# A change to a kernel

A Trainium2 kernel in raw Bass. Each change is traced through the code before it is run; then its result is given, and at the end why.

## The inputs

The reference program's inputs, by name, type and shape:

~~~text
x: float32 [4096, 128]
adj: float32 [4096, 4096]
L0_gnn_d_list: float32 [3, 4096]
L0_gnn_weight: float32 [128, 128]
L0_gnn_filt: float32 [3, 4096]
L0_gnn_bias: float32 [128]
L1_gnn_t: float32 [1]
L1_gnn_alpha: float32 [1]
L1_gnn_W: float32 [128, 128]
L1_gnn_b: float32 [128]
L2_gnn_W1: float32 [128, 128]
L2_gnn_b1: float32 [128]
L2_gnn_W2: float32 [128, 128]
L2_gnn_b2: float32 [128]
L3_gnn_W: float32 [128, 256]
L3_gnn_b: float32 [128]
~~~

## The kernel

This version passes the check below. Parts that the changes do not touch are left out, as marked.

~~~python
from contextlib import ExitStack
import concourse.bass as bass
from concourse import mybir
F32 = mybir.dt.float32
F16 = mybir.dt.float16
BF16 = mybir.dt.bfloat16
U32 = mybir.dt.uint32
ALU = mybir.AluOpType
ACT = mybir.ActivationFunctionType
AXX = mybir.AxisListType.X
P = 128
CHUNK = 512
# ... lines 13 to 42 left out
def gnn_kernel(nc, x, adj, d_list, w0, filt, bias0, alpha, w1, b1, wz, bz, w2, b2, w3, b3, out):
    N, D = x.shape
    JD = d_list.shape[0]
    KT = N // P
    NCH = N // CHUNK
    NAT_UNITS = KT // TPC
# ... lines 49 to 52 left out
    x_dram = [None, nc.dram_tensor("x1_scratch", [N, D], F32).ap(), nc.dram_tensor("x2_scratch", [N, D], F32).ap(),
              nc.dram_tensor("x3_scratch", [N, D], F32).ap()]
    x_dram[0] = x
    y_dram = nc.dram_tensor("y_scratch", [N, D], F32).ap()
    part_dram = nc.dram_tensor("part_scratch", [NCH, P, CHUNK], F32).ap()
    with ExitStack() as ctx:
# ... lines 59 to 62 left out
        def sem(name):
            return ctx.enter_context(nc.semaphore(name))
# ... lines 65 to 88 left out
        zT = yop[0][:, :, :, :].rearrange("p h t f -> p h (t f)")
        def res_rows(half, c0, chunks):
            held = yop[0][:, half, c0 * TPC:(c0 + chunks) * TPC, :].rearrange("p t f -> p (t f)")
            return held.bitcast(F32).rearrange("p (c t f) -> p c t f", c=chunks, t=TPC // 2)
        hT = sb("hT", [P, CHUNK], F32)
        xT = sb("xT", [P, CHUNK], F32)
        t_nat = sb("t_nat", [P, TPC, D], F32)
        xin = sb("xin", [P, TPC, D], F32)
        assert near_end + tile_elems <= region_elems
# ... lines 98 to 103 stand in the diff
        tiles = tiles + [region[:, near_end:near_end + tile_elems].rearrange("p (h n) -> p h n", h=2)]
        assert len(tiles) == TILE_SLOTS
        ident = sb("ident", [P, P], F32)
        w0_sb, wz_sb = (sb(n, [D, D], F32) for n in ("w0_sb", "wz_sb"))
        w2_sb = w0_sb
        wT = sb("wT", [D, 3, D], F32)
        ident16 = wT[:, 0, 0:D // 2].bitcast(BF16)
        bias = {k: sb(f"bias{k}", [P, D], F32) for k in (1, 2, 3)}
        bias[4], bias[5] = bias[2], bias[1]
# ... lines 113 to 122 left out
        dinv = sb("dinv", [P, KT], F32)
        dinv2 = inv_deg
        droot = dinv
        stats = sb("stats", [P, TPC, 6], F32)
        mv = sb("mv", [P, TPC, 2], F32)
        std = sb("std", [P, TPC], F32)
        rstd = sb("rstd", [P, TPC], F32)
# ... lines 130 to 137 left out
        S = bias[3][:, :].rearrange("p (t r) -> p t r", r=TOP)
# ... lines 139 to 143 left out
        pnat = ps("pnat", [P, TPC, D])
        pxT = ps("pxT", [P, CHUNK])
        setup_rows = pnat[:, 0, 0:JD * KT]
        def sq_bank(par):
            return pt[3][:, :].bitcast(BF16)[0:3, par * CHUNK:(par + 1) * CHUNK]
        wide = [acc[0][:, :], acc[1][:, :], pnat[:, :, :].rearrange("p t f -> p (t f)"), pxT[:, :]]
# ... lines 150 to 157 left out
        par_loaded, late_loaded, consts, ident_made = [sem(f"par_loaded{q}") for q in range(2)], sem("late_loaded"), sem("consts"), sem("ident_made")
        x0_loaded = [sem(f"x0_loaded{q}") for q in range(X_PARTS)]
        y0_ready = sem("y0_ready")
        setup_pe, setup_dve = sem("setup_pe"), sem("setup_dve")
        nat_loaded = [sem(f"nat_loaded{s}") for s in range(4)]
        rows_summed_act, rows_summed_dve = sem("rows_summed_act"), sem("rows_summed_dve")
        tr_done, high_done, low_done = sem("tr_done"), sem("high_done"), sem("low_done")
        stage_used = sem("stage_used")
        stage_stored = [[sem(f"stage_stored{s}_{part}") for part in range(len(STORES))] for s in range(2)]
        unit_loaded = [sem(f"unit_loaded{s}") for s in range(UPC)]
# ... lines 168 to 176 stand in the diff
        chain_dve, rows_closed = sem("chain_dve"), sem("rows_closed")
        chain_pool, S_scaled = sem("chain_pool"), sem("S_scaled")
        sq_ready, sqT_full, sqT_ready = sem("sq_ready"), sem("sqT_full"), sem("sqT_ready")
        near_full, near_copied, near_used = sem("near_full"), sem("near_copied"), sem("near_used")
        d2_ready, S_ready, deg_ready, root_ready = sem("d2_ready"), sem("S_ready"), sem("deg_ready"), sem("root_ready")
        dinv_ready, yhi_ready, yw_full, yw_ready = sem("dinv_ready"), sem("yhi_ready"), sem("yw_full"), sem("yw_ready")
        x2_loaded = [sem(f"x2_loaded{b}") for b in range(2)]
        y_stored = [sem(f"y_stored{b}") for b in range(2)]
        tile_loaded = [sem(f"tile_loaded{s}") for s in range(TILE_SLOTS)]
        tile_used = sem("tile_used")
        late_loaded_unit = [sem(f"late_loaded_unit{s}") for s in range(UPC)]
        late_used = sem("late_used")
        res_loaded = sem("res_loaded")
        gath_used, x3_used = sem("gath_used"), sem("x3_used")
        x3_loaded = [sem(f"x3_loaded{t}") for t in range(X3_BUFFERS)]
        gath_loaded = [sem(f"gath_loaded{t}") for t in range(TPC)]
        def nth(passes, p, c):
            return passes.index(p) * NCH + c + 1
        ALL = [0, 1, 2, 3, 4, 5]
        XT = [2, 3, 4, 5]
        XTS = [2, 4, 5]
# ... lines 198 to 203 stand in the diff
                  if KEPT + (u + 1) * UNIT > early_tiles(c)]
        def slot1(c, u):
            return LAST_SLOT1 if (c, u) == (NCH - 1, UPC - 1) else u
        def units1(slot):
            return [unit for unit in UNITS1 if slot1(*unit[:2]) == slot]
        def released1(k):
            c, u = UNITS1[k][:2]
            return (acc_full, nth(ALL, 1, c)) if u == UPC - 1 else (unit_used, used1(k))
        def used1(k):
# ... lines 213 to 220 left out
        def late_released(k):
            if ends_chunk(k):
                return acc_full, nth(ALL, *LATE[k][:2])
            return late_used, sum(1 for before in range(k + 1) if not ends_chunk(before))
        def late_loads(k):
            return LATE_SLOTS[:k + 1].count(LATE_SLOTS[k])
        def each_chunk(eng, body, unrolled=2):
            for c in range(unrolled):
                body(c, c % 2, c // 2)
            with eng.Fori(unrolled // 2, NCH // 2) as pair:
                body(pair * 2, 0, pair)
                body(pair * 2 + 1, 1, pair)
        def first(c):
            return isinstance(c, int) and c == 0
        def rows(t, c):
            return t[bass.ds(c * CHUNK, CHUNK), :].rearrange("(t p) f -> p t f", p=P)
        def per_row(v, c):
            return v[:, bass.ds(c * TPC, TPC)].unsqueeze(2).to_broadcast([P, TPC, D])
        def over_tiles(v):
            return v[:, :].unsqueeze(1).to_broadcast([P, TPC, D])
        PARAM_LOADS = [(t_nat[:, 0, :], w1), (t_nat[:, 1:3, :], w3.rearrange("o (h f) -> o h f", h=2)),
# ... lines 242 to 249 left out
        def _(sp):
            def load_natural(c, par, m):
                for u in range(NAT_UNITS):
                    s = u % 4
                    if not (isinstance(c, int) and c == 0 and u < 4):
                        before = c * NAT_UNITS + (u - 4) + 1
                        sp.wait_ge(tr_done, before * TPC)
                        sp.nop(nofuse=True)
                        sp.wait_ge(rows_summed_dve, before * ROW_PIECES)
                        sp.nop(nofuse=True)
                        sp.wait_ge(rows_summed_act, before * ROW_PIECES)
                    sp.dma_start(nat[s], adj[bass.ds(c * CHUNK, CHUNK), u * CHUNK:(u + 1) * CHUNK]
                                 .rearrange("(t p) k -> p t k", p=P)).then_inc(nat_loaded[s], 16)
                    if first(c) and u < X_PARTS:
# ... lines 264 to 266 left out
            each_chunk(sp, load_natural)
# ... lines 268 to 288 left out
            def stream(p):
                def units(c, par, m):
                    order = range(UPC)
                    if p == 2 and first(c):
                        order = sorted(order, key=lambda u: (UNITS1.index(units1(u)[-1]), u))
                    for u in order:
                        if p == 2 and first(c):
# ... lines 296 to 303 left out
                each_chunk(sp, units)
# ... lines 305 to 329 left out
            sp.wait_ge(yop_ready, nth(YOP, "y", NCH - 1))
# ... lines 331 to 336 left out
        def _(pool):
            pool.memset(ident[:, :], 0.0).then_inc(ident_made, 1)
            pool.memset(ones3[:, :], 0.0).then_inc(ident_made, 1)
            pool.memset(eps_ln[:, :], 1e-5).then_inc(consts, 1)
            pool.memset(eps_d2[:, :], 1e-10).then_inc(consts, 1)
            pool.memset(gath_all[:, :, :, :], 0.0).then_inc(consts, 1)
            pool.wait_ge(ident_made, 2)
            pool.memset(ones3[0:3, :], 1.0).then_inc(consts, 1)
            pool.affine_select(out=ident[:, :], in_=ident[:, :], compare_op=ALU.not_equal, fill=1.0, base=0,
                               pattern=[[-1, P]], channel_multiplier=1).then_inc(ident_made, 1)
            for dst, src in PARAM_LOADS[1::2]:
                pool.dma_start(dst, src).then_inc(par_loaded[1], 16)
            def store_units(c, par, m):
                for u in range(UPC):
                    s = (par * UPC + u) % 2
                    for part, (k0, k1) in enumerate(STORES):
                        pool.wait_ge(low_done, c * KT + KEPT + u * UNIT + k1)
                        pool.nop(nofuse=True)
                        cols = slice(k0 * 2 * CHUNK, k1 * 2 * CHUNK)
# ... lines 356 to 370 stand in the diff
                if c > 2:
# ... lines 372 to 380 stand in the diff
            def load_x2(g):
                pool.dma_start(x2_in[g % 2], rows(x_dram[2], g)).then_inc(x2_loaded[g % 2], 16)
            pool.wait_ge(acc_full, 4 * NCH)
            load_x2(0)
            load_x2(1)
            steps = [0]
            def step(ins):
                steps[0] = steps[0] + 1
                ins.then_inc(chain_pool, 1)
                pool.wait_ge(chain_pool, steps[0])
            def distances(g_tiles, g):
                pool.wait_ge(near_used, (g + 1) * TPC)
                step(nc.gpsimd.tensor_scalar(S[:, g_tiles, :], top8[:, g_tiles, 0:TOP], -2.0 / (Z_SCALE * Z_SCALE), None,
                                             ALU.mult))
                step(nc.gpsimd.tensor_tensor(S[:, g_tiles, :], S[:, g_tiles, :],
                                             sq[:, g_tiles].unsqueeze(2).to_broadcast([P, TPC, TOP]), ALU.add))
                nc.gpsimd.tensor_scalar(S[:, g_tiles, :], S[:, g_tiles, :], 0.0, None, ALU.max).then_inc(d2_ready, 1)
            def degree_sums(g_tiles, g):
                pool.wait_ge(S_ready, 2 * g + 2)
                step(nc.gpsimd.tensor_tensor(droot[:, g_tiles], rs[:, g_tiles], S[:, g_tiles, 0], ALU.add))
                for r in range(1, TOP):
                    last = nc.gpsimd.tensor_tensor(droot[:, g_tiles], droot[:, g_tiles], S[:, g_tiles, r], ALU.add)
                    if r < TOP - 1:
                        step(last)
                last.then_inc(deg_ready, 1)
            def scales(g_tiles, g):
                pool.wait_ge(dinv_ready, g + 1)
                nc.gpsimd.tensor_tensor(S[:, g_tiles, :], S[:, g_tiles, :], dinv2[:, g_tiles].unsqueeze(2)
                                        .to_broadcast([P, TPC, TOP]), ALU.mult).then_inc(S_scaled, 1)
            def low_y(g_tiles, g):
# ... lines 411 to 413 left out
                for t in range(TPC):
                    kt = g * TPC + t
                    last = nc.gpsimd.tensor_scalar(x2[:, t, :], x2[:, t, :], dinv2y[:, kt:kt + 1], None, ALU.mult)
                step(last)
                nc.gpsimd.tensor_tensor(yop[1][:, 1, g_tiles, :], x2, yop[1][:, 0, g_tiles, :], ALU.subtract
                                        ).then_inc(yop_ready, 1)
            for g in range(NCH):
# ... lines 421 to 423 left out
                pool.dma_start(rows(y_dram, g), yw[g % 2]).then_inc(y_stored[g % 2], 16)
                if g + 2 < NCH:
                    pool.wait_ge(yop_ready, nth(YOP, "y", g))
# ... lines 427 to 429 left out
            x2_rows = x_dram[2].rearrange("(c t p) f -> p t c f", p=P, t=TPC)
            for t in range(TPC):
                pool.dma_start(res_rows(t // 2, 0, NCH)[:, :, t % 2, :], x2_rows[:, t, :, :]).then_inc(res_loaded, 16)
            pool.wait_ge(near_used, KT)
            for b in range(2):
                pool.wait_ge(y_stored[b], 16 * NCH // 2)
            for c in range(NCH):
                for t in range(TPC):
                    if c > 0:
                        pool.wait_ge(gath_used, (c - 1) * TPC + t + 1)
                    for r in range(TOP):
                        pool.indirect_dma_start(gath[t][:, r, :], None, y_dram,
# ... lines 442 to 448 stand in the diff
                pool.dma_start(gath[c % X3_BUFFERS], rows(x_dram[3], c)).then_inc(x3_loaded[c % X3_BUFFERS], 16)
        def act_epilogue(act, p, c, par):
            n = nth(ALL, p, c)
            if p in (2, 5):
                act.wait_ge(xT_full, nth(XT, p, c))
                if not (p == 2 and isinstance(c, int) and c == 0):
                    act.wait_ge(nat_full, n - 1)
                act.wait_ge(hT_ready, n - 1)
                turned = late_turn if p == 5 else pxT
                nc.scalar.activation(xT[:, :], turned[:, :], ACT.Copy,
                                     scale=one_alpha[:, 0:1] if p == 2 else 1.0).then_inc(xT_ready, 1)
            if p in (0, 3, 4, 5) or (p == 1 and isinstance(c, int) and c < 2):
                act.wait_ge(acc_full, n)
                if not (p == 0 and isinstance(c, int) and c == 0):
                    act.wait_ge(nat_full, n - 1)
# ... lines 464 to 477 stand in the diff
                act.dma_start(dst, src).then_inc(par_loaded[0], 16)
            act.wait_ge(consts, 3)
            def split_high(c, par, m):
                for kt in range(KT):
                    g = c * KT + kt
                    act.wait_ge(tr_done, g + 1)
                    if kt < KEPT:
                        dst = kept[:, bass.ds(c, 1), kt, 0, :].rearrange("p c n -> p (c n)")
                    else:
                        u = (kt - KEPT) // UNIT
                        s = (par * UPC + u) % 2
                        if (kt - KEPT) % UNIT == 0 and not (isinstance(c, int) and c * UPC + u < 2):
# ... lines 490 to 493 left out
                        for part, (k0, k1) in enumerate(STORES):
                            if (kt - KEPT) % UNIT == k0 and not (isinstance(c, int) and c * UPC + u < 2):
# ... lines 496 to 498 left out
                    if kt % 2 == 1:
# ... lines 500 to 503 left out
                        if kt == 1 and not (isinstance(c, int) and c < 2):
                            act.wait_ge(rows_closed, c - 1)
                        if not (first(c) and u == 0):
                            act.wait_ge(rows_summed_act, n - 1)
                        discard = (xin, xout)[t // 2][:, :, :].rearrange("p t f -> p (t f)").bitcast(BF16)
                        nc.scalar.activation(discard[:, 0:CHUNK], nat[u % 4][:, t, :], ACT.Copy,
                                             accum_out=rs_part[par][:, u, t:t + 1]).then_inc(rows_summed_act, 1)
                    if kt == 7 and not first(c):
                        act_epilogue(act, 0, c - 1, 1 - par)
                    if kt == KT - 1 and not (isinstance(c, int) and c < 2):
                        act.wait_ge(part_full, c - 1)
                        if not isinstance(c, int) or c > 2:
# ... lines 516 to 519 left out
                        act.dma_start(part_dram[bass.ds(c, 1), :, :].rearrange("c p n -> (c p) n"), xT[:, :]
                                      ).then_inc(part_stored, 16)
            each_chunk(act, split_high, 4)
            act_epilogue(act, 0, NCH - 1, 1)
            act.wait_ge(deg_ready, 1)
            nc.scalar.activation(droot[:, :], rs[:, :], ACT.Sqrt).then_inc(root_ready, 1)
            for p in (1, 2):
                each_chunk(act, lambda c, par, m, p=p: act_epilogue(act, p, c, par))
            def copy_squares(c, par):
                act.wait_ge(sqT_full, c + 1)
# ... lines 530 to 535 stand in the diff
                    n = i * NCH + j
                    act.wait_ge(near_full, n + 1)
                    nc.scalar.activation(near[i % 2][:, j * CHUNK:(j + 1) * CHUNK], pt[n % NEAR_BANKS][:, :],
                                         ACT.Copy).then_inc(near_copied, 1)
            for c in range(4):
                third(c, c % 2, c // 2)
            with act.Fori(2, NCH // 2 - 1) as pair:
                third(pair * 2, 0, pair)
                third(pair * 2 + 1, 1, pair)
            third(NCH - 2, 0, NCH // 2 - 1)
# ... lines 546 to 593 left out
                    elif step_of == 2:
                        high_y(g)
                    else:
                        scale_yw(g)
            act.wait_ge(xT_ready, nth(XTS, 4, NCH - 1))
            for c in range(SUMS_AHEAD):
                act_epilogue(act, 4, c, None)
            for c in range(NCH):
                act_finish(act, 4, c)
                if c + SUMS_AHEAD < NCH:
# ... lines 604 to 610 stand in the diff
            def step(ins):
                count[0] = count[0] + 1
                ins.then_inc(chain_dve, 1)
                dve.wait_ge(chain_dve, count[0])
            steps_of = {}
            start_of = {}
            def counted(kind, c, body):
                if isinstance(c, int) and c == 0:
                    start_of[kind] = count[0]
                else:
                    count[0] = c * steps_of[kind] + start_of[kind]
                before = count[0]
                body()
                if isinstance(c, int) and c == 0:
                    steps_of[kind] = count[0] - before
            def close(kind, chunks=NCH):
                count[0] = start_of[kind] + chunks * steps_of[kind]
            def split(p, src, c):
                buf = yop[OPERAND[p + 1]]
# ... lines 630 to 636 stand in the diff
                dve.nop(nofuse=True)
                for t in range(TPC):
                    last = nc.vector.bn_aggr(mv[:, t, :], stats[:, t, :])
# ... lines 640 to 649 stand in the diff
            def residual_bias():
                dve.wait_ge(res_loaded, 16 * TPC)
                for half in range(2):
                    held = res_rows(half, 0, NCH).rearrange("p c t f -> p (c t) f")
                    step(nc.vector.tensor_tensor(held, held, bias[4][:, :].unsqueeze(1).to_broadcast([P, 2 * NCH, D]), ALU.add))
            def residual(c):
                dve.wait_ge(nat_full, nth(ALL, 4, c))
                for t in range(TPC):
                    half, within = divmod(t, TPC // 2)
                    held = res_rows(half, c, 1)[:, 0, within, :]
                    last = nc.vector.scalar_tensor_tensor(held, late_nat[:, t, :],
                                                          dinv2[:, c * TPC + t:c * TPC + t + 1], held, ALU.mult, ALU.add)
                last.then_inc(nat_read, 1)
            def mix_tile(c, t):
                dve.wait_ge(gath_loaded[t], 16 * TOP * (c + 1))
                step(nc.vector.tensor_tensor(gath[t], gath[t], S[:, c * TPC + t, :].unsqueeze(2)
                                             .to_broadcast([P, TOP, D]), ALU.mult))
                nc.vector.tensor_reduce(t_nat[:, t, :], gath[t].rearrange("p r f -> p f r"), AXX, ALU.add
                                        ).then_inc(gath_used, 1)
            def close_mix(c):
                dve.wait_ge(gath_used, (c + 1) * TPC)
                dve.wait_ge(nat_read, nth(ALL, 4, c))
                for half in range(2):
                    tiles_h = slice(half * TPC // 2, (half + 1) * TPC // 2)
                    last = nc.vector.tensor_tensor(t_nat[:, tiles_h, :], t_nat[:, tiles_h, :], res_rows(half, c, 1)[:, 0, :, :],
                                                   ALU.add)
# ... lines 676 to 682 stand in the diff
                    dve.wait_ge(acc_full, n)
                    dve.wait_ge(nat_full, n - 1)
                    nc.vector.scalar_tensor_tensor(hT[:, :], acc[par][:, :], alpha_acc[:, 0:1], xT[:, :], ALU.mult,
                                                   ALU.add).then_inc(hT_ready, 1)
                if p == 1 and not (isinstance(c, int) and c < 2):
                    dve.wait_ge(part_loaded, 16 * (c - 1))
                    dve.wait_ge(acc_full, n)
                    dve.wait_ge(nat_full, n - 1)
                    nc.vector.scalar_tensor_tensor(hT[:, :], acc[par][:, :], 1.0 / (A_SCALE * Y_SCALE[0]), xT[:, :],
# ... lines 692 to 699 stand in the diff
                if p in (2, 3):
                    factor = {2: inv_deg, 3: dinv}[p]
                    nc.vector.tensor_tensor(t_nat[:, :, :], pnat[:, :, :], per_row(factor, c), ALU.mult).then_inc(nat_read, 1)
                    dve.wait_ge(nat_read, n)
                    step(nc.vector.tensor_tensor(t_nat[:, :, :], t_nat[:, :, :], over_tiles(bias[p]), ALU.add))
                if p == 5:
                    nc.vector.tensor_tensor(t_nat[:, :, :], late_nat, over_tiles(bias[5]), ALU.add).then_inc(nat_read, 1)
                    dve.wait_ge(nat_read, n)
                if p == 5:
                    dve.wait_ge(x3_loaded[c % X3_BUFFERS], 16 * (c // X3_BUFFERS + 1))
                    step(nc.vector.scalar_tensor_tensor(t_nat[:, :, :], t_nat[:, :, :], 0.0, gath[c % X3_BUFFERS],
# ... lines 711 to 723 stand in the diff
                                                        ALU.mult, ALU.max))
                    dve.sem_inc(z_ready, 1)
                    step(nc.vector.tensor_tensor(xin[:, :, :], xout[:, :, :], xout[:, :, :], ALU.mult))
                    step(nc.vector.tensor_reduce(sq[:, bass.ds(c * TPC, TPC)], xin[:, :, :], AXX, ALU.add))
                    if not (isinstance(c, int) and c < 2):
                        dve.wait_ge(sqT_full, c - 1)
                    step(nc.vector.tensor_scalar(sq_rest[:, 0:TPC], sq[:, bass.ds(c * TPC, TPC)],
                                                 -0.5 * Z_SCALE * Z_SCALE, None, ALU.mult))
                    for k in range(3):
                        step(nc.vector.tensor_copy(sq_parts[par][:, :, k], sq_rest[:, 0:TPC]))
                        if k < 2:
                            step(nc.vector.tensor_tensor(sq_rest[:, 0:TPC], sq_rest[:, 0:TPC], sq_parts[par][:, :, k],
                                                         ALU.subtract))
                    dve.sem_inc(sq_ready, 1)
                    dve.wait_ge(xT_full, nth(XT, 3, c))
                    zh = zT[:, 0, bass.ds(c * CHUNK, CHUNK)]
                    step(nc.vector.tensor_scalar(zh, pxT[:, :], Z_SCALE, None, ALU.mult))
# ... lines 741 to 752 stand in the diff
                dve.wait_ge(x0_loaded[q], 16)
                step(nc.vector.tensor_scalar(yop[0][:, 0, tiles_q, :], x0[:, tiles_q, :], Y_SCALE[-1], None, ALU.mult))
                nc.vector.scalar_tensor_tensor(yop[0][:, 1, tiles_q, :], x0[:, tiles_q, :], Y_SCALE[-1],
                                               yop[0][:, 0, tiles_q, :], ALU.mult, ALU.subtract).then_inc(y0_ready, 1)
            def setup_products():
                for loaded in par_loaded:
                    dve.wait_ge(loaded, 16 * PARAMS // 2)
                step(nc.vector.tensor_tensor(hT[0:rows_j, P:2 * P], hT[0:rows_j, 0:P], hT[0:rows_j, P:2 * P], ALU.mult))
                step(nc.vector.tensor_tensor(hT[0:rows_j, 0:P], hT[0:rows_j, 0:P], hT[0:rows_j, P:2 * P], ALU.mult))
                dve.sem_inc(setup_dve, 1)
                nc.vector.tensor_scalar(one_alpha[:, :], alpha_c[:, :], -1.0, 1.0, ALU.mult, ALU.add).then_inc(setup_dve, 1)
                nc.vector.tensor_scalar(alpha_acc[:, :], alpha_c[:, :], 1.0 / (A_SCALE * Y_SCALE[1]), None,
                                        ALU.mult).then_inc(setup_dve, 1)
            def setup_copies():
                dve.wait_ge(setup_pe, 2)
                nc.vector.tensor_copy(wT[:, :, :], pxT[:, 0:3 * D].rearrange("p (w f) -> p w f", w=3)).then_inc(setup_dve, 1)
                nc.vector.tensor_reduce(scale[:, :], setup_rows.rearrange("p (j t) -> p t j", j=JD), AXX,
                                        ALU.add).then_inc(setup_dve, 1)
                dve.wait_ge(setup_dve, SETUP_DVE)
            y0_part(0)
            def scale_projected(c):
                dve.wait_ge(nat_full, nth(ALL, 0, c))
                nc.vector.tensor_tensor(t_nat[:, :, :], pnat[:, :, :], per_row(scale, c), ALU.mult).then_inc(nat_read, 1)
            def split_projected(c):
                dve.wait_ge(nat_read, nth(ALL, 0, c))
                split(0, t_nat[:, :, :], c)
            def split_low(c, par, m):
                for kt in range(KT):
# ... lines 781 to 788 left out
                    nc.vector.scalar_tensor_tensor(lo, pt[kt % 4][:, :], A_SCALE, hi, ALU.mult,
                                                   ALU.subtract).then_inc(low_done, 1)
                    if first(c) and kt in (4, 11, 18):
                        y0_part((4, 11, 18).index(kt) + 1)
                    if first(c) and kt == 7:
                        setup_products()
                    if first(c) and kt == 24:
                        setup_copies()
                    if kt % 2 == 0:
# ... lines 798 to 800 left out
                        nc.vector.tensor_reduce(rs_part[par][:, u, t:t + 1], nat[u % 4][:, t, :],
                                                AXX, ALU.add).then_inc(rows_summed_dve, 1)
                    if kt == 14 and not first(c):
                        scale_projected(c - 1)
                    if kt == 15 and not first(c):
                        counted(0, c - 1, lambda: split_projected(c - 1))
                dve.wait_ge(rows_summed_dve, (c + 1) * NAT_UNITS * ROW_PIECES)
                dve.wait_ge(rows_summed_act, (c + 1) * NAT_UNITS * ROW_PIECES)
                nc.vector.tensor_reduce(rs[:, bass.ds(c * TPC, TPC)], rs_part[par][:, :, :].rearrange("p u t -> p t u"),
                                        AXX, ALU.add).then_inc(rows_closed, 1)
            each_chunk(dve, split_low)
            scale_projected(NCH - 1)
            counted(0, NCH - 1, lambda: split_projected(NCH - 1))
            close(0)
            dve.wait_ge(rows_closed, NCH)
            dve.sem_inc(deg_ready, 1)
            step(nc.vector.tensor_scalar(inv_deg[:, :], rs[:, :], alpha_c[:, 0:1], one_alpha[:, 0:1], ALU.mult, ALU.add))
            step(nc.vector.tensor_scalar(zero_deg[:, :], inv_deg[:, :], 0.0, None, ALU.is_equal))
            step(nc.vector.tensor_tensor(inv_deg[:, :], inv_deg[:, :], zero_deg[:, :], ALU.add))
            step(nc.vector.reciprocal(inv_deg[:, :], inv_deg[:, :]))
            step(nc.vector.tensor_scalar(zero_deg[:, :], zero_deg[:, :], -1.0, 1.0, ALU.mult, ALU.add))
            step(nc.vector.tensor_tensor(inv_deg[:, :], inv_deg[:, :], zero_deg[:, :], ALU.mult))
# ... lines 823 to 829 stand in the diff
            step(nc.vector.tensor_copy(ident16, ident[:, :]))
            epilogues(3)
            def search(i):
                dve.wait_ge(near_copied, (i + 1) * NCH)
                step(nc.vector.max(top8[:, i, :], near[i % 2]))
                nc.vector.max_index(idx8(i), top8[:, i, :], near[i % 2]).then_inc(near_used, 1)
            def inverse(g):
                g_tiles = slice(g * TPC, (g + 1) * TPC)
                dve.wait_ge(root_ready, g + 2)
                step(nc.vector.reciprocal(dinv2[:, g_tiles], droot[:, g_tiles]))
                nc.vector.tensor_scalar(dinv2y[:, g_tiles], dinv2[:, g_tiles], Y_SCALE[3], None, ALU.mult
# ... lines 841 to 848 left out
            dve.wait_ge(late_loaded, 16 * LATE_PARAMS)
            for c in range(NCH):
                for t in range(TPC + 1):
                    if (c, t) == (0, 1):
                        residual_bias()
                    for ahead in RESIDUAL_AT.get((c, t), []):
                        residual(ahead)
                    if t < TPC:
                        mix_tile(c, t)
# ... lines 858 to 864 stand in the diff
            elif p == 4:
                pe.wait_ge(x2_loaded[c % 2], 16 * (c // 2 + 1))
# ... lines 867 to 874 stand in the diff
                    src = gath[buffer]
            if p == 4:
                pe.wait_ge(xT_ready, nth(XTS, 4, c) - 1)
                if c > 0:
                    pe.wait_ge(yw_ready, c)
            elif not first(c):
                if p == 3:
                    pe.wait_ge(zT_read, c)
                else:
                    pe.wait_ge(xT_ready, nth(XTS, p, c) - 1)
            elif p == 3:
                pe.wait_ge(xT_ready, nth(XTS, 2, NCH - 1))
            elif p == 5:
                pe.wait_ge(xT_ready, nth(XTS, 4, NCH - 1))
                pe.wait_ge(yw_ready, NCH)
            turned = late_turn if p >= 4 else pxT
            for t in range(TPC):
                last = nc.tensor.transpose(turned[:, t * P:(t + 1) * P], src[:, t, :], ident[:, :])
            last.then_inc(xT_full, 1)
        def pe_project(pe, p, c):
# ... lines 895 to 898 left out
            if not (p == 0 and first(c)):
                pe.wait_ge(nat_read, n - 1)
            into = late_nat if p >= 4 else pnat[:, :, :]
# ... lines 902 to 915 left out
                last = nc.tensor.matmul(util_nat[:, t, :], xT[:, t * P:(t + 1) * P], w2_sb[:, :], start=True, stop=True)
            last.then_inc(yw_full, 1)
        def pe_squares(pe, c, par):
            pe.wait_ge(sq_ready, c + 1)
            if not (isinstance(c, int) and c < 2):
                pe.wait_ge(sqT_ready, c - 1)
            for t in range(TPC):
                last = nc.tensor.transpose(sq_bank(par)[:, t * P:(t + 1) * P], sq_parts[par][:, t, :], ident16)
            last.then_inc(sqT_full, 1)
# ... lines 925 to 933 stand in the diff
            y = yop[OPERAND[p]]
            nc.tensor.matmul(into, y[:, 0, kt, :], high, start=(kt == first_tile), stop=False)
            nc.tensor.matmul(into, y[:, 0, kt, :], low, start=False, stop=False)
            return nc.tensor.matmul(into, y[:, 1, kt, :], high, start=False, stop=(kt == last_tile))
        @block.tensor
        def _(pe):
            pe.wait_ge(ident_made, 3)
            rows_j = JD * KT
            def setup_transposes():
                for loaded in par_loaded:
                    pe.wait_ge(loaded, 16 * PARAMS // 2)
                for k in range(3):
                    last = nc.tensor.transpose(pxT[:, k * D:(k + 1) * D], t_nat[:, k, :], ident[:, :])
# ... lines 947 to 954 left out
            def products_of(c, par, kt, between):
                hi, lo = stored(c, par, kt)
                pe.wait_ge(low_done, c * KT + kt + 1)
                if kt < early_tiles(c):
                    if kt % TPC == 0:
                        pe.wait_ge(yop_ready, nth(YOP, 0, kt // TPC))
# ... lines 961 to 969 left out
                if first(c) and kt % XT_PART == 0:
                    pe.wait_ge(y0_ready, kt // XT_PART + 1)
                if kt == 0 and not (isinstance(c, int) and c < 2):
# ... lines 973 to 983 left out
            def transposing_chunk(c, par, m):
                for kt in range(KT):
# ... lines 986 to 988 left out
                    if not (first(c) and kt < 4):
# ... lines 990 to 999 left out
                    elif not first(c):
# ... lines 1001 to 1005 left out
                    if first(c) and kt == 20:
                        setup_transposes()
                    if not first(c):
                        pe_epilogue_at(pe, kt, 0, c - 1)
                if first(c):
# ... lines 1011 to 1015 left out
            def product_pass(p, before):
                source = p - 1
                def chunk(c, par, m):
                    n = nth(ALL, p, c)
                    pe.wait_ge(hT_ready, n - 2)
                    for kt in range(KT):
# ... lines 1022 to 1024 left out
                        if first(c) and kt % TPC == 0:
                            pe.wait_ge(yop_ready, nth(YOP, source, kt // TPC))
# ... lines 1027 to 1032 left out
                                pe.wait_ge(unit_loaded[slot],
                                           16 * (units1(slot).index((c, u, (kt - KEPT) % UNIT)) + 1))
                            if p > 1 and (kt - KEPT) % UNIT == 0:
                                pe.wait_ge(unit_loaded[u], 16 * (len(units1(u)) + (p - 2) * NCH + c + 1))
                            hi, lo = (ring[slot][:, (kt - KEPT) % UNIT, h, :] for h in range(2))
                        last = products(p, acc[par][:, :], kt, hi, lo, start)
                        if kt == KT - 1:
                            last.then_inc(acc_full, 1)
                        elif kt >= KEPT and (kt - KEPT) % UNIT == UNIT - 1:
                            last.then_inc(unit_used, 1)
# ... lines 1043 to 1053 stand in the diff
                else:
                    each_chunk(pe, chunk)
            product_pass(1, 0)
            product_pass(2, 1)
            product_pass(3, 2)
            def closeness(i, columns):
                zh, zl = (zT[:, h, i * P:(i + 1) * P] for h in range(2))
                for j in columns:
                    n = i * NCH + j
                    cols = slice(j * CHUNK, (j + 1) * CHUNK)
# ... lines 1064 to 1075 left out
            pe_turn(pe, 3, NCH - 1)
# ... lines 1077 to 1083 left out
            def wide_products(kt):
                pe.wait_ge(yop_ready, nth(YOP, "y", kt // TPC))
# ... lines 1086 to 1097 left out
            for i in range(KT):
# ... lines 1099 to 1101 left out
                if g >= 0 and step_of == 0:
                    pe_turn(pe, 4, g)
# ... lines 1104 to 1107 left out
            for n, kt in enumerate(WIDE_REST):
                wide_products(kt)
                if n == 0:
                    pe_turn(pe, 4, NCH - 1)
# ... lines 1112 to 1142 left out
            def kept_column(kt):
                pe.wait_ge(yop_ready, nth(YOP, 4, kt // TPC))
# ... lines 1145 to 1149 left out
            def unit_columns(u, c):
                kts = range(KEPT + u * UNIT, KEPT + (u + 1) * UNIT)
                pe.wait_ge(yop_ready, nth(YOP, 4, kts[-1] // TPC))
# ... lines 1153 to 1161 left out
            pe_turn(pe, 5, 0, (0, 1))
            for c in range(WIDE5):
                chunk_columns(5, c, KEPT5[UPC], KEPT - 1).then_inc(acc_full, 1)
            def finish_chunk(c):
                pe_project(pe, 5, c)
                if c + 1 < NCH:
                    pe_turn(pe, 5, c + 1, ((c + 1) % X3_BUFFERS, (c + 1) // X3_BUFFERS + 1))
# ... lines 1169 to 1195 left out
~~~

## The check

Each version is built for the chip and then run in the instruction-level simulator with its race detector on. The run must end, and the outputs must be finite and agree with the reference within bounds. A version can fail by a data race, a semaphore race, a deadlock, NaN or inf, wrong values, a read of memory that it has not written, or a refusal by the build. The simulator fills memory that was never written with NaN and refuses most reads of bytes that still belong to an earlier tile.

## Change 1, to the kernel above

~~~diff
--- before.py
+++ after.py
@@ -98,6 +98,7 @@
         xout = sb("xout", [P, TPC, D], F32)
         gath_all = sb("gath_all", [P, TPC, TOP, D], F32)
         gath = [gath_all[:, t, :, :] for t in range(TPC)]
+        xins, xouts = [xin, gath_all[:, 0, :, :]], [xout, gath_all[:, 1, :, :]]
         sqT = gath_all[:, :, :, :].rearrange("p t r f -> p (t r f)").bitcast(BF16)
         tiles = tiles + [held[:, :, :].rearrange("p t f -> p (t f)").bitcast(F16).rearrange("p (h n) -> p h n", h=2)
                          for held in (xin, xout)]
@@ -168,9 +169,9 @@
         unit_used = sem("unit_used")
         acc_full, hT_ready, nat_full, nat_read = sem("acc_full"), sem("hT_ready"), sem("nat_full"), sem("nat_read")
         xT_full, xT_ready, zT_read = sem("xT_full"), sem("xT_ready"), sem("zT_read")
-        xin_loaded, xin_free = sem("xin_loaded"), sem("xin_free")
+        xin_loaded, xin_free = [sem(f"xin_loaded{b}") for b in range(2)], sem("xin_free")
         var_ready, std_ready, yop_ready = sem("var_ready"), sem("std_ready"), sem("yop_ready")
-        xout_ready, xout_stored = sem("xout_ready"), sem("xout_stored")
+        xout_ready, xout_stored = sem("xout_ready"), [sem(f"xout_stored{b}") for b in range(2)]
         z_ready = sem("z_ready")
         part_full, part_ready = sem("part_full"), sem("part_ready")
         part_stored, part_loaded = sem("part_stored"), sem("part_loaded")
@@ -198,6 +199,13 @@
         XIN = [1, 2, 4, 5]
         XINL = [1, 2]
         YOP = [0, 1, 2, "y", 4]
+        PAIRS = NCH // 2
+        def stored_before(p, c, m):
+            if p <= 2:
+                return m if p == 1 else PAIRS + m
+            return 2 * PAIRS + c if p == 4 else 2 * PAIRS + NCH + c
+        def out_buffer(p, par):
+            return par if p in (1, 2) else 0
         def early_tiles(c):
             return c * TPC if c >= LATEST_EARLY else max(0, (c - 1) * TPC)
         UNITS1 = [(c, u, max(0, early_tiles(c) - KEPT - u * UNIT)) for c in range(NCH) for u in range(UPC)
@@ -356,15 +364,14 @@
                         pool.dma_start(at_dram[bass.ds(c, 1), u, :, cols].rearrange("c p n -> (c p) n"),
                                        stage_flat[s][:, cols]).then_inc(stage_stored[s][part], 16)
             each_chunk(pool, store_units)
-            def load_xin(p, source, c, first):
-                if not first:
-                    pool.wait_ge(xin_free, nth(XIN, p, c) - 1)
+            def load_xin(p, source, c, par):
+                if not (p == 1 and isinstance(c, int) and c < 2):
+                    pool.wait_ge(xin_free, nth(XIN, p, c) - 2)
                 pool.nop(nofuse=True)
-                pool.dma_start(xin[:, :, :], rows(source, c)).then_inc(xin_loaded, 16)
+                pool.dma_start(xins[par][:, :, :], rows(source, c)).then_inc(xin_loaded[par], 16)
             def residual_chunk(c, par, m):
-                if isinstance(c, int):
-                    pool.wait_ge(xout_stored, 16 * (nth(XIN, 1, 0) if c == 0 else nth(XIN, 1, NCH - 1)))
-                load_xin(2, x_dram[1], c, False)
+                pool.wait_ge(xout_stored[par], 16 * (m + 1) if isinstance(c, int) else 16 * PAIRS)
+                load_xin(2, x_dram[1], c, par)
             for c in range(NCH):
                 if c == 2:
                     pool.wait_ge(part_stored, 16 * (NCH - 2))
@@ -372,9 +379,11 @@
                     pool.wait_ge(hT_ready, nth(ALL, 1, c - 1))
                 if c >= 2:
                     pool.dma_start(xT[:, :], part_dram[c, :, :]).then_inc(part_loaded, 16)
-                load_xin(1, x_dram[0], c, c == 0)
+                load_xin(1, x_dram[0], c, c % 2)
             each_chunk(pool, residual_chunk)
-            pool.wait_ge(xout_stored, 16 * nth(XIN, 2, NCH - 1))
+            for b in range(2):
+                pool.wait_ge(xout_stored[b], 16 * 2 * PAIRS)
+            pool.memset(gath_all[:, :, :, :], 0.0).then_inc(consts, 1)
             for dst, src in [(w2_sb[:, :], w2), (bias[4][:, :], b2.partition_broadcast(P)),
                              (bias[5][:, :], b3.partition_broadcast(P))]:
                 pool.dma_start(dst, src).then_inc(late_loaded, 16)
@@ -442,7 +451,7 @@
                                                 bass.IndirectOffsetOnAxis(ap=idx8(c * TPC + t)[:, r:r + 1], axis=0)
                                                 ).then_inc(gath_loaded[t], 16)
             pool.wait_ge(gath_used, NCH * TPC)
-            pool.wait_ge(xout_stored, 16 * nth(XIN, 4, NCH - 1))
+            pool.wait_ge(xout_stored[0], 16 * (2 * PAIRS + NCH))
             for c in range(NCH):
                 if c >= X3_BUFFERS:
                     pool.wait_ge(x3_used, c - X3_BUFFERS + 1)
@@ -464,14 +473,15 @@
                 nc.scalar.activation(hT[:, :], late_acc(p, c) if p >= 4 else acc[par][:, :], ACT.Copy,
                                      scale=1.0 / (A_SCALE * Y_SCALE[p - 1])).then_inc(hT_ready, 1)
             if p in (1, 2, 5):
-                act_finish(act, p, c)
-        def act_finish(act, p, c):
+                act_finish(act, p, c, par)
+        def act_finish(act, p, c, par=None):
             act.wait_ge(var_ready, nth(XIN, p, c))
             nc.scalar.activation(std[:, :], mv[:, :, 1], ACT.Sqrt, bias=eps_ln[:, 0:1]).then_inc(std_ready, 1)
             target = {1: x_dram[1], 2: x_dram[2], 4: x_dram[3], 5: out}[p]
             act.wait_ge(xout_ready, nth(XIN, p, c))
             act.nop(nofuse=True)
-            act.dma_start(rows(target, c), xout[:, :, :]).then_inc(xout_stored, 16)
+            b = out_buffer(p, par)
+            act.dma_start(rows(target, c), xouts[b][:, :, :]).then_inc(xout_stored[b], 16)
         @block.scalar
         def _(act):
             for dst, src in PARAM_LOADS[::2]:
@@ -530,6 +540,8 @@
                 nc.scalar.activation(sqT[0:3, bass.ds(c * CHUNK, CHUNK)], sq_bank(par), ACT.Copy).then_inc(sqT_ready, 1)
             def third(c, par, m):
                 act_epilogue(act, 3, c, par)
+                if isinstance(c, int) and c == 0:
+                    act.wait_ge(consts, 5)
                 copy_squares(c, par)
             def copy_near(i, columns):
                 for j in columns:
@@ -604,7 +616,7 @@
                     act_epilogue(act, 4, c + SUMS_AHEAD, None)
             for c in range(NCH):
                 act_epilogue(act, 5, c, None)
-            act.wait_ge(xout_stored, 16 * nth(XIN, 5, NCH - 1))
+            act.wait_ge(xout_stored[0], 16 * (2 * PAIRS + 2 * NCH))
         @block.vector
         def _(dve):
             count = [0]
@@ -630,7 +642,8 @@
                 hi, lo = buf[:, 0, bass.ds(c * TPC, TPC), :], buf[:, 1, bass.ds(c * TPC, TPC), :]
                 step(nc.vector.tensor_scalar(hi, src, Y_SCALE[p], None, ALU.mult))
                 nc.vector.scalar_tensor_tensor(lo, src, Y_SCALE[p], hi, ALU.mult, ALU.subtract).then_inc(yop_ready, 1)
-            def layernorm(p, c):
+            def layernorm(p, c, par=None, m=None):
+                b = out_buffer(p, par)
                 for t in range(TPC):
                     last = nc.vector.bn_stats(stats[:, t, :], t_nat[:, t, :])
                 step(last)
@@ -640,10 +653,10 @@
                 last.then_inc(var_ready, 1)
                 dve.wait_ge(std_ready, nth(XIN, p, c))
                 step(nc.vector.reciprocal(rstd[:, :], std[:, :]))
-                if not (p == 1 and isinstance(c, int) and c == 0):
-                    dve.wait_ge(xout_stored, 16 * (nth(XIN, p, c) - 1))
+                if not (p == 1 and isinstance(c, int) and c < 2):
+                    dve.wait_ge(xout_stored[b], 16 * stored_before(p, c, m))
                 for t in range(TPC):
-                    last = nc.vector.tensor_scalar(xout[:, t, :], t_nat[:, t, :], mv[:, t, 0:1], rstd[:, t:t + 1],
+                    last = nc.vector.tensor_scalar(xouts[b][:, t, :], t_nat[:, t, :], mv[:, t, 0:1], rstd[:, t:t + 1],
                                                    ALU.subtract, ALU.mult)
                 last.then_inc(xout_ready, 1)
                 dve.wait_ge(xout_ready, nth(XIN, p, c))
@@ -676,7 +689,7 @@
                 step(last)
                 layernorm(4, c)
                 split(4, xout[:, :, :], c)
-            def epilogue(p, c, par):
+            def epilogue(p, c, par, m=None):
                 n = nth(ALL, p, c)
                 if p == 2:
                     dve.wait_ge(xT_ready, nth(XTS, p, c))
@@ -692,8 +705,8 @@
                                                    ALU.mult, ALU.add).then_inc(hT_ready, 1)
                 dve.wait_ge(nat_full, n)
                 if p == 1:
-                    dve.wait_ge(xin_loaded, 16 * nth(XINL, p, c))
-                    nc.vector.tensor_tensor(t_nat[:, :, :], pnat[:, :, :], xin[:, :, :], ALU.add).then_inc(nat_read, 1)
+                    dve.wait_ge(xin_loaded[par], 16 * (stored_before(p, c, m) + 1))
+                    nc.vector.tensor_tensor(t_nat[:, :, :], pnat[:, :, :], xins[par][:, :, :], ALU.add).then_inc(nat_read, 1)
                     dve.wait_ge(nat_read, n)
                     dve.sem_inc(xin_free, 1)
                     step(nc.vector.tensor_tensor(t_nat[:, :, :], t_nat[:, :, :], over_tiles(bias[1]), ALU.add))
@@ -711,13 +724,13 @@
                                                         ALU.max, ALU.add))
                     dve.sem_inc(x3_used, 1)
                 if p == 2:
-                    dve.wait_ge(xin_loaded, 16 * nth(XINL, p, c))
-                    step(nc.vector.scalar_tensor_tensor(t_nat[:, :, :], t_nat[:, :, :], 0.0, xin[:, :, :],
+                    dve.wait_ge(xin_loaded[par], 16 * (stored_before(p, c, m) + 1))
+                    step(nc.vector.scalar_tensor_tensor(t_nat[:, :, :], t_nat[:, :, :], 0.0, xins[par][:, :, :],
                                                         ALU.max, ALU.add))
                     dve.sem_inc(xin_free, 1)
                 if p == 3:
                     if isinstance(c, int) and c == 0:
-                        dve.wait_ge(xout_stored, 16 * nth(XIN, 2, NCH - 1))
+                        dve.wait_ge(xout_stored[0], 16 * 2 * PAIRS)
                     else:
                         dve.wait_ge(xT_full, nth(XT, 3, c) - 1)
                     step(nc.vector.scalar_tensor_tensor(xout[:, :, :], t_nat[:, :, :], 0.1, t_nat[:, :, :],
@@ -741,12 +754,12 @@
                     nc.vector.scalar_tensor_tensor(zT[:, 1, bass.ds(c * CHUNK, CHUNK)], pxT[:, :], Z_SCALE, zh,
                                                    ALU.mult, ALU.subtract).then_inc(zT_read, 1)
                     return
-                layernorm(p, c)
+                layernorm(p, c, par, m)
                 if p == 2:
-                    step(nc.vector.tensor_tensor(t_nat[:, :, :], xout[:, :, :], per_row(dinv, c), ALU.mult))
+                    step(nc.vector.tensor_tensor(t_nat[:, :, :], xouts[par][:, :, :], per_row(dinv, c), ALU.mult))
                     split(2, t_nat[:, :, :], c)
                 elif p != LAST:
-                    split(p, xout[:, :, :], c)
+                    split(p, xouts[out_buffer(p, par)][:, :, :], c)
             rows_j = JD * KT
             def y0_part(q):
                 tiles_q = slice(q * XT_PART, (q + 1) * XT_PART)
@@ -823,7 +836,7 @@
             dve.wait_ge(root_ready, 1)
             step(nc.vector.reciprocal(dinv[:, :], droot[:, :]))
             def epilogues(p):
-                each_chunk(dve, lambda c, par, m: counted(p, c, lambda: epilogue(p, c, par)))
+                each_chunk(dve, lambda c, par, m: counted(p, c, lambda: epilogue(p, c, par, m)))
                 close(p)
             epilogues(1)
             epilogues(2)
@@ -858,7 +871,7 @@
                 close_mix(c)
             for c in range(NCH):
                 epilogue(5, c, None)
-        def pe_turn(pe, p, c, x3=None):
+        def pe_turn(pe, p, c, x3=None, par=None, m=None):
             if p == 3:
                 pe.wait_ge(z_ready, c + 1)
                 src = xout
@@ -867,8 +880,8 @@
                 src = x2_in[c % 2]
             else:
                 if p == 2:
-                    pe.wait_ge(xin_loaded, 16 * nth(XINL, p, c))
-                    src = xin
+                    pe.wait_ge(xin_loaded[par], 16 * (stored_before(p, c, m) + 1))
+                    src = xins[par]
                 else:
                     buffer, loads = x3
                     pe.wait_ge(x3_loaded[buffer], 16 * loads)
@@ -925,9 +938,9 @@
         TURN_AT = {2: 2, 3: 20}
         PROJECT_AT = {0: 11, 1: 4, 2: 10, 3: 3}
         SQUARES_AT = 26
-        def pe_epilogue_at(pe, kt, p, c):
+        def pe_epilogue_at(pe, kt, p, c, par=None, m=None):
             if TURN_AT.get(p) == kt:
-                pe_turn(pe, p, c)
+                pe_turn(pe, p, c, None, par, m)
             if PROJECT_AT[p] == kt:
                 pe_project(pe, p, c)
         def products(p, into, kt, high, low, first_tile=0, last_tile=KT - 1):
@@ -1043,11 +1056,11 @@
                         if not first(c):
                             if p == 1 and kt == KT - 1 and kt - start < PROJECT_AT[p]:
                                 pe_project(pe, p, c - 1)
-                            pe_epilogue_at(pe, kt - start, p, c - 1)
+                            pe_epilogue_at(pe, kt - start, p, c - 1, 1 - par, m - (1 - par))
                             if p == 3 and kt == SQUARES_AT:
                                 pe_squares(pe, c - 1, 1 - par)
                         else:
-                            pe_epilogue_at(pe, kt, before, NCH - 1)
+                            pe_epilogue_at(pe, kt, before, NCH - 1, 1, PAIRS - 1)
                 if p == 1:
                     for c in range(NCH):
                         chunk(c, c % 2, c // 2)
~~~

### Trace

1. Hunks, in the diff's order.
- Line 98: `xins = [xin, gath_all[:, 0]]`, `xouts = [xout, gath_all[:, 1]]`. SBUF aliases, no new bytes.
- Line 168: `xin_loaded` and `xout_stored` become pairs.
- Line 198: `PAIRS`, `stored_before`, `out_buffer`.
- Pool: loads go to `xins[par]` with an `xin_free` distance of 2. Residual waits are per buffer. After pass 2 come two `xout_stored` waits and a new `memset` of `gath_all`, `consts` +1.
- Pool before x3: threshold on `xout_stored[0]`.
- ACT: stores from `xouts[b]`, wait `consts` 5 in `third`, new final wait.
- DVE: `layernorm`, `epilogue`, `split` use indexed buffers.
- PE: `pe_turn` and `pe_epilogue_at` take par and m.

2. Shapes. `S` views `bias[3]` [P, D] as (t r) with r=TOP. `sq[:, c*TPC...]` and `KT // TPC` give NCH chunks, with CHUNK=512, P=128 and TPC=4. `gath[c % X3_BUFFERS]` is already a whole destination for `rows(x_dram[3], c)`, which is [P, TPC, D]. So TOP equals TPC and `gath_all[:, 0, :, :]` has the shape of `xin`. Closed by that line.

3. Load counts. Each `xin_loaded[b]` gets PAIRS loads in pass 1 and PAIRS in pass 2. Take NCH=8, PAIRS=4. Pass 1, c=0 waits 16·1 on [0]; c=5 (m=2) waits 16·3 on [1]; c=7 waits 16·4. Pass 2, c=0 waits 16·5 and c=7 waits 16·8. All equal the loads issued on that buffer.
Can two loads be in flight on one semaphore? Load n waits `xin_free >= n-2`, and the DVE raises `xin_free` only after reading load n-2, which it waited for. Pass 1 c=2: n=3, needs 1, c=0 freed. Pass 2 c=0: n=9, needs 7, pass 1 c=6 freed (buffer 0). Pass 2 c=1: needs 8, c=7 freed (buffer 1). No overlap.

4. Does the PE still read `xins[par]` when it is freed? In pass 2 the free follows `dve.wait_ge(nat_full, n)`. That projection uses `xT`, which ACT made after `xT_full`, which the PE raised after the transposes. Closed.
PE arguments: chunk c=4 (par 0, m 2) turns c=3 with par 1 and `m - 1` = 1. Chunk c=5 (par 1, m 2) turns c=4 with par 0 and m 2. The tail passes (7, 1, 3). All correct. Pass 0 calls leave None, and `TURN_AT` has no key 0. Pass 3 never uses m.

5. Store counts. `xout_stored[b]` reaches 16·4 after pass 1 and 16·8 after pass 2. Pass 1 c=2 (m=1) waits 16·1 on [0]; pass 2 c=0 waits 16·4; pass 2 c=7 waits 16·7 on [1]. Pass 4 c waits 16·(8+c), pass 5 c waits 16·(16+c), both on [0]. The final ACT wait is 16·24. Each agrees with the preceding store of that buffer, so one store per semaphore is in flight.

6. DRAM read of x1. Residual c=0 waits [0] for 16, which is x1 chunk 0 stored. c=1 waits [1] for 16. From c=2 on the wait is 16·4, all pass 1 stores of that parity, so chunk c is landed. Does this cycle? Pass 2 c=2 also needs `xin_free >= 9`, met by pass 2 c=0, whose load is already issued. No deadlock. DVE step counts inside `counted` are unchanged in number.

7. First writes of `gath_all`. The initial memset carries a `consts` increment; ACT waits `consts` 3 before `split_high`, the DVE raises `low_done` after it, and the pool waits `low_done` in `store_units` before `load_xin`. So the load to `xins[1]` follows the first memset. Whether x0 or another early buffer overlaps `gath_all` is in lines left out.

8. Later users. `sqT` is all of `gath_all`; ACT writes its rows 0:3 after `consts` 5. The increments are eps_ln, eps_d2, gath_all, ones3, new memset: exactly 5. Closed on the side after the memset. `residual` and gathers come after `near_used`.

9. The side before the memset: is every earlier access to `gath_all` finished? Pool lines: `pool.wait_ge(xout_stored[b], 16 * 2 * PAIRS)` for both b, then `pool.memset(gath_all[:, :, :, :], 0.0)`.
Loads to `xins[1]`: finished, since the DVE consumed them before the last `xout_ready`. PE reads: as in step 4, finished. Store DMAs: waited for.
DVE reads of `xouts[1]`: for pass 2, c=7, par=1, `layernorm` ends with `last.then_inc(xout_ready, 1)` and a wait on it. Then comes `step(nc.vector.tensor_tensor(t_nat[:, :, :], xouts[par][:, :, :], per_row(dinv, c), ALU.mult))`, which reads `gath_all[:, 1]`.

10. What orders that read before the memset? The pool's chain is: normalising `tensor_scalar`, `xout_ready`, ACT `dma_start`, `xout_stored[1]` = 128, pool memset. The DVE multiply starts after `xout_ready` and is not in that chain. Its own increment goes to `chain_dve`, which the pool never waits on. The following `split(2, ...)` raises `yop_ready`, and the pool waits for no such value before the memset. The pool's last `xin_free` wait is `nth(XIN, 2, 7) - 2` = 14, raised by chunk 5, earlier still. ACT issues the store without waiting for the multiply.
So the read and the write of `gath_all[:, 1]` are on two engines with nothing between them.

11. Was this hazard closed before by the engine? The old `xout` at this point was next written by the DVE itself in pass 3, with `chain_dve` steps between. The pool's write is new. In time the read may well finish first: the Trainium skill's page "DMA: Bandwidth & Descriptors" puts about 2 µs on a DMA's completion. That is a duration, not an order. The architecture page states that engines run in parallel and synchronise only through semaphores.

12. Other buffers. Chunk 6's read of `xouts[0]` does not touch `gath_all`. Pass 3 c=0 writes `xout` after `xout_stored[0]` 128. Chunk 5's read of `xouts[1]` precedes chunk 7's on the DVE with steps between. `late_loaded` DMAs after the memset overwrite `w2_sb` and `bias[2]`, `bias[1]`, all last read before the last `xout_ready`. The x3 loads wait 16·(8+8) on [0], the last pass 4 store. Nothing further.

13. Ranking. Counts, parities and thresholds hold, and no cycle was found. The one open pair is the DVE multiply reading `xouts[1]` in pass 2, chunk NCH-1, against the pool memset of `gath_all`. It is unordered on every schedule, whatever the timing, and values would likely stay right. The forecast is that the race detector reports a data race there.

Verdict before the run: it fails with a data race (chance of passing: 13 in 100).

### Result

The version failed with a data race.

~~~text
RaceCondition: Single-core race (core 0)
WRITE(gath_all) without proper synchronization with prior op READ(gath_all) which is DVE instruction #737, but this WRITE is only synchronized with DVE instructions through #736.
Prior Instruction I-5472 : DVE TensorTensor out=[dt.float32@t_nat_set:[[512, 128], [1, 512]]] in=[dt.float32@gath_all_set+512:[[2048, 128], [1, 512]], dt.float32@dinv_set:R[DVE_tmp_5473][[32, 128], [1, 4], [0, 128]]] op=AluOpType.mult  update:S[chain_dve]++1
Current Instruction I-1399 :  PL Memset wait:S[xout_stored1]>=128 out=[dt.float32@gath_all_set:[[2048, 128], [1, 2048]]] mode=Const constant=0  update:S[consts]++1
~~~

## Trying a fix

Steps 9 and 10 found it: DVE #737 is the `per_row(dinv, c)` multiply reading `gath_all` at offset 512, `xouts[1]`; the memset's `xout_stored1` >= 128 reaches only #736. The pool must wait for `yop_ready` of pass 2's last split, which follows that multiply's `step`.

~~~diff
--- before.py
+++ after.py
@@ -384,4 +384,5 @@
             for b in range(2):
                 pool.wait_ge(xout_stored[b], 16 * 2 * PAIRS)
+            pool.wait_ge(yop_ready, nth(YOP, 2, NCH - 1))
             pool.memset(gath_all[:, :, :, :], 0.0).then_inc(consts, 1)
             for dst, src in [(w2_sb[:, :], w2), (bias[4][:, :], b2.partition_broadcast(P)),
~~~

The threshold is 3 * NCH, one increment per split of passes 0, 1 and 2. The last follows the waited multiply, so the memset is ordered after it. The "y" increments come later from the pool itself, and the DVE needs nothing from the memset to finish pass 2, so neither a semaphore race nor a cycle is expected. The remaining risk is a second fault in pass 3 or later, which the first report hid. Chance of passing: 83 in 100.

The patched version passed the check.

The feared later fault did not show in the simulator; the patched version was not run on a chip. The wait cures the fault and keeps both buffer pairs. The memset and the `late_loaded` loads now also wait for the last pass 2 split, two instructions beyond the multiply. No other printed place needs the same wait.

## Why change 1 failed

The Trainium skill's architecture page gives the rule: engines run in parallel, and only semaphores order them. A finished store ends the DMA's read, not a later DVE read. Before the change, Pool had no such memset, and DVE's own queue and `chain_dve` steps kept reader and next writer of `xout` apart. On a chip the read is likely to finish during the store, but harm is possible and not settled (not run).

The trace in hindsight. The forecast was right. Steps 9 and 10 decided it, and their counts hold: the message's threshold agrees with NCH = 8, and the last `xin_free` wait is 16 − 2 = 14, raised by chunk 5.

One clause is false, without effect: step 4 says that pass 0 calls leave None, but in `product_pass(1, 0)` the first chunk calls `pe_epilogue_at(pe, kt, before, NCH - 1, 1, PAIRS - 1)` with `before` = 0. `TURN_AT` has no key 0, so these arguments are never used. Step 4's clause that the pass 2 projection uses `xT` is loose: in the left-out `pe_project` lines it takes `hT`, and the printed lines show the DVE making `hT` from `xT`. The order holds without that clause, because the DVE itself waits for `xT_ready` before it raises `xin_free`.

Step 7 rests on left-out lines for "the DVE raises `low_done` after it", since the DVE wait on ACT is not printed. Step 8 orders `residual` by `near_used` without a printed line, but `residual` works on `yop[0]` and not on `gath_all`. Step 12's claim on `w2_sb` also needs left-out `pe_project` lines.

The patched version leaves the counts of steps 3 to 6 unchanged, and its pass supports them in the simulator.

To carry over. When a buffer gains an alias and another engine later writes the region, check that every earlier access through the alias, and not only its store, is ordered before that write.
